# A change to a kernel

A Trainium2 kernel in raw Bass. Each change is traced through the code before it is run; then its result is given, and at the end why.

## The inputs

From the reference program:

~~~python
kernel_name = 'mk_macaron_d2_jaxref_r8_f82ae6'
~~~

The reference program's inputs, by name, type and shape:

~~~text
L0_attn_x: float32 [8, 512, 128]
L0_attn_q_w1: float32 [128, 128]
L0_attn_q_b1: float32 [128]
L0_attn_q_w2: float32 [128, 128]
L0_attn_q_b2: float32 [128]
L0_attn_k_w1: float32 [128, 128]
L0_attn_k_b1: float32 [128]
L0_attn_k_w2: float32 [128, 128]
L0_attn_k_b2: float32 [128]
L0_attn_v_w: float32 [128, 128]
L0_attn_v_b: float32 [128]
L0_attn_g_w: float32 [128, 128]
L0_attn_g_b: float32 [128]
L0_attn_p_w: float32 [128, 128]
L0_attn_p_b: float32 [128]
L0_ffn_gate_w: float32 [128, 24]
L0_ffn_gate_b: float32 [24]
L0_ffn_w1: float32 [24, 128, 512]
L0_ffn_b1: float32 [24, 512]
L0_ffn_w2: float32 [24, 512, 128]
L0_ffn_b2: float32 [24, 128]
L1_attn_wq: float32 [128, 128]
L1_attn_wk: float32 [128, 128]
L1_attn_wv: float32 [128, 128]
L1_ffn_router_w: float32 [128, 8]
L1_ffn_router_b: float32 [8]
L1_ffn_sw1: float32 [128, 256]
L1_ffn_sb1: float32 [256]
L1_ffn_sw2: float32 [256, 128]
L1_ffn_sb2: float32 [128]
L1_ffn_rw1: float32 [8, 128, 256]
L1_ffn_rb1: float32 [8, 256]
L1_ffn_rw2: float32 [8, 256, 128]
L1_ffn_rb2: float32 [8, 128]
~~~

## The kernel

This version passes the check below. Parts that the changes do not touch are left out, as marked.

~~~python
from collections import defaultdict, namedtuple
from contextlib import ExitStack
import concourse.bass as bass
import numpy as np
from concourse import mybir
F32 = mybir.dt.float32
F16 = mybir.dt.float16
I32 = mybir.dt.int32
ALU = mybir.AluOpType
ACT = mybir.ActivationFunctionType
AX = mybir.AxisListType
VECTOR, SYNC = mybir.EngineType.DVE, mybir.EngineType.SP
P = 128
D = 128
BATCHES, SEQ = 8, 512
STREAMS = 2
SB = BATCHES // STREAMS
BT = SEQ // P
NT = SB * BT
# ... lines 20 to 26 stand in the diff
HEAD_SCALE = HEAD_DIM ** -0.5
ATTN_SCALE = D ** -0.5
# ... lines 29 to 34 stand in the diff
        self.name, self.E, self.H, self.teams = name, experts, hidden, teams
        self.chunks = hidden // P
# ... lines 37 to 39 left out
        self.tiles = -(-bound // BT) * BT
# ... lines 41 to 47 stand in the diff
        return range(team * self.members, (team + 1) * self.members)
    def rows(self, team):
        return range(team * self.groups, (team + 1) * self.groups)
L0 = Layer("l0", 24, 512, 1)
L1 = Layer("l1", 8, 256, 2)
MAX_TILES = max(l.tiles * l.teams for l in (L0, L1))
assert L1.tiles <= L0.tiles and L0.teams == 1
LAYER = [L0, L0, L1, L1]
ROUNDS = len(LAYER)
MATS = ["q1", "k1", "v", "g", "q2", "k2", "p", "wq", "wq_swap", "wk", "wk_swap", "wv"]
def columns(widths):
    at, out = 0, {}
    for name, n in widths:
        out[name] = (at, at + n)
        at += n
# ... lines 63 to 74 stand in the diff
PE, SC, VE, GP, SY, DMA = "TensorE", "ScalarE", "VectorE", "GpSimd", "SyncE", "DMA"
# ... lines 76 to 78 left out
RAW_BUFFERS = 8
# ... lines 80 to 87 left out
W1_PARTS = [Ev("w1_0", 0, 0, e) for e in range(L0.E)] + [Ev("w1_1", 0, 0, u) for u in range(L1.E // L1.unit)]
# ... lines 89 to 95 stand in the diff
    return [(SY, 0.45, 0.0), (DMA, kib / 250, 2.0)]
def work(ev):
    layer = LAYER[min(ev.p, ROUNDS - 1)]
    n = layer.E * layer.nt / 1000
    unit = layer.unit
# ... lines 101 to 110 stand in the diff
        "r_soft": [[(VE, 0.6, 0.1), (SC, 1.6, 0.1)]], "r_norm": [[(VE, 0.7, 0.1)]],
# ... lines 112 to 114 left out
        "scatter": [[(GP, 1.27 * TOP_K * layer.nt, 2.2)]], "gather": [[(GP, 1.27 * TOP_K * BT, 2.4)]], "add": [[(VE, 2.4, 0.1)]],
# ... lines 116 to 122 stand in the diff
        "la_mix": [[(PE, 1.1, 0.2), (VE, 1.6, 0.1), (SY, 0.45, 0.0), (DMA, 1.5, 2.0)]], "la_moved": [[(SY, 0.45, 0.0), (DMA, 1.5, 2.0)]],
# ... lines 124 to 133 left out
        self.at, self.before, self.landings = {}, {}, {None: 0}
# ... lines 135 to 138 left out
    def take(self, user, landings=1):
        self.at[user], self.before[user] = self.free.pop(0)
        self.landings[user] = self.landings[self.before[user]] + landings
    def give(self, user):
        self.free.append((self.at[user], user))
# ... lines 144 to 147 left out
    def __init__(self, steps, rank, parent=None):
        self.steps, self.rank, self.parent, self.children = steps, rank, parent, 0
Sleep = namedtuple("Sleep", "time")
Take = namedtuple("Take", "pool users landings")
Await = namedtuple("Await", "keys")
Join = namedtuple("Join", "courses")
Run = namedtuple("Run", "ev hooks")
class Plan:
# ... lines 156 to 159 left out
        self.late_sets, self.raw = Pool(0), Pool(RAW_BUFFERS)
        self.turned, self.second, self.blocks, self.hid, self.y = Pool(4), Pool(5), Pool(5), Pool(3), Pool(2)
        self.tensor = Pool(1)
        self.now, self.count, self.events, self.done, self.waiting, self.kept = 0.0, 0, [], set(), [], STREAMS
        for rank, steps in [((-1,), self.prepare())] + [((s,), self.stream(s)) for s in range(STREAMS)]:
# ... lines 165 to 174 left out
    def spawn(self, steps, rank, parent=None):
        process = Process(steps, rank, parent)
        self.at(self.now, lambda: self.advance(process))
# ... lines 178 to 211 left out
    def give(self, pool, user):
        pool.give(user)
        self.serve(pool)
# ... lines 215 to 217 left out
    def mark(self, key):
        self.done.add(key)
        self.look()
# ... lines 221 to 250 left out
        _, _, length, ev, ended = first
# ... lines 252 to 258 left out
    def stage(self, kind, s, p, i, hooks=None):
        ev, hooks = Ev(kind, s, p, i), dict(hooks or {})
        n, reader = BANKS.get(kind, (0, None))
        users = [(ev, j) for j in range(n)]
        if n:
            yield Take(self.banks, users, 1)
        if reader:
            more = hooks.get(reader)
            def read():
                for user in users:
                    self.give(self.banks, user)
                if more:
                    more()
            hooks[reader] = read
        yield Run(ev, hooks)
    def prepare(self):
        def load(kind, s=0, i=0):
            yield from self.stage(kind, s, 0, i)
            self.mark((kind, s, i))
        def part(n):
# ... lines 279 to 287 stand in the diff
            self.spawn(load("load_x", 0, b), rank)
        for kind in ("load_const", "load_weights", "load_half", "zero"):
# ... lines 290 to 294 left out
        yield Sleep(9.0)
# ... lines 296 to 307 stand in the diff
            yield Sleep(self.now + ZERO_PACE)
# ... lines 309 to 313 left out
    def normed(self, role, s, p, b):
        norm, turn = Ev("norm_" + role, s, p, b), Ev("turn_" + role, s, p, b)
# ... lines 316 to 337 left out
        layer, turn = LAYER[p], Ev("turn_g", s, p, b)
# ... lines 339 to 353 left out
        for user in users:
# ... lines 355 to 357 left out
        user = Ev("set", s, p, b)
# ... lines 359 to 377 left out
        yield Join([self.stage(kind, s, p, b, read) for kind in ("ca_q", "ca_k", "ca_v")])
        for kind in ("ca_score", "ca_flip", "ca_out"):
# ... lines 380 to 396 left out
        layer, user = LAYER[p], Ev("set", s, p, SB)
        turn = lambda kind, hooks=None: self.stage(kind, s, p, team, hooks)
# ... lines 399 to 427 left out
        layer = LAYER[p]
        per_group = BT // layer.unit
        units = range(team * layer.units, (team + 1) * layer.units)
        rank, turn = (2 * p + s, 3, team), Ev("experts", s, p, team)
# ... lines 432 to 480 left out
        for unit in units:
# ... lines 482 to 497 left out
        yield Join([self.team(s, p, team) for team in range(LAYER[p].teams)])
# ... lines 499 to 511 left out
        yield Join([self.batch(s, p, b) for b in LAYER[min(p, ROUNDS - 1)].batches(team)])
# ... lines 513 to 523 left out
    def __init__(self, sem, order, raises, s=None):
        self.sem, self.value, self.raises = sem, {}, raises
        total = 0
        for ev in order:
# ... lines 528 to 530 left out
    def after(self, ev, j=None):
        n = self.raises[ev.kind] if j is None else j + 1
        return self, self.value[ev] + n
    def after_all(self, evs):
        return self, max(self.after(ev)[1] for ev in evs)
class Lane:
    def __init__(self, engine):
        self.do, self.passed = engine, {}
    def wait_ge(self, signal, value):
        if self.passed.get(signal, 0) < value:
            self.passed[signal] = value
            self.do.wait_ge(signal.sem, value)
class Landing:
    def __init__(self, sem, pool):
        self.sem, self.pool = sem, pool
    def after(self, user):
        return self, 16 * self.pool.landings[user]
def spans(n):
    return [slice(P * i, P * i + P) for i in range(n)]
def tiles(ap, n=BT):
# ... lines 551 to 557 stand in the diff
        def sb(name, shape, dt):
            return ctx.enter_context(nc.sbuf_tensor(name, shape, dt))
        def bank(name, shape=(P, SEQ), dt=F32):
            return ctx.enter_context(nc.psum_tensor(name, list(shape), dt))
        def slots(name, n, shape=(SEQ,), dt=F32):
            mem = sb(name, [P, n, *shape], dt)
            return [mem[:, i] for i in range(n)]
        x_res = [sb(f"x_res{s}", [P, NT, D], F32) for s in range(STREAMS)]
# ... lines 566 to 572 stand in the diff
        share = [sb(f"share{s}", [P, TOP_K, NT], F32) for s in range(STREAMS)]
        tile_expert = [sb(f"tile_expert{s}", [1, 2, MAX_TILES], I32) for s in range(STREAMS)]
# ... lines 575 to 589 stand in the diff
        route_wide = slots("route_wide", STREAMS * L1.teams, (4 * L1.E * L1.nt + L1.E // 2,))
# ... lines 591 to 594 left out
        rows_dram = [[nc.dram_tensor(f"rows{s}_{n}", [(L1.tiles if n else L0.tiles) * P, 2 * D], F16, kind="Internal").ap()
                      for n in range(L1.teams)] for s in range(STREAMS)]
        y_dram = {layer: [[nc.dram_tensor(f"y_{layer.name}{s}_{n}", [layer.tiles * P, D], F32, kind="Internal").ap()
                           for n in range(layer.teams)] for s in range(STREAMS)] for layer in (L0, L1)}
# ... lines 599 to 606 stand in the diff
            return half[:, HCOL[name][0]:HCOL[name][1]]
        def block_of(layer, e):
            return block_parts(blocks[layer][:, e * layer.block:(e + 1) * layer.block], layer.H)
# ... lines 610 to 613 left out
        def bank_of(ev, j=0):
            return banks[plan.banks.at[ev, j]]
# ... lines 616 to 620 left out
        def xn_of(role, ev):
            return xn_mem[plan.xn.at[Ev("norm_" + role, *ev[1:])]]
        def xt_of(role, ev):
            return xt_mem[plan.xt.at[Ev("turn_" + role, *ev[1:])]]
        def halves(rows):
            return rows.bitcast(F16).rearrange("p (t h d) -> p t h d", t=BT, h=2)
        def raw_of(ev):
            return plan.raw.at[Ev("w1" + ev.kind[5:], *ev[1:])]
# ... lines 629 to 645 left out
        def signal(name, engine, s=None, **raises):
            return Signal(ctx.enter_context(nc.semaphore(name)), plan.order[engine], raises, s)
# ... lines 648 to 651 left out
        class Loaded:
# ... lines 653 to 659 stand in the diff
        rows_zeroed = [[Loaded(f"rows_zeroed{s}_{n}") for n in range(L1.teams)] for s in range(STREAMS)]
# ... lines 661 to 681 left out
        rows_high = signals("rows_high", SC, turn_g=1)
# ... lines 683 to 688 left out
        w1_high = signal("w1_high", SC, split_0=1, split_1=L1.unit)
# ... lines 690 to 692 left out
        rows_low = signals("rows_low", VE, turn_g=1)
# ... lines 694 to 700 stand in the diff
        counted = signals("counted", VE, r_rank=1)
# ... lines 702 to 717 left out
        zero_made = signal("zero_made", GP, zeros=1)
        def split_of(ev):
            return Ev("split" + ev.kind[2:], *ev[1:])
        w1_splits = [split_of(ev) for ev in W1_PARTS]
        def bank_read(ev, j):
# ... lines 723 to 728 stand in the diff
                return shared_gelu[s].after(ev, j)
# ... lines 730 to 776 left out
        def before_set(lane, ev, b):
            pool, user = plan.sets_for(ev.p), Ev("set", ev.s, ev.p, b)
# ... lines 779 to 784 stand in the diff
                        lane.wait_ge(zeroed, zero_landings(s, n))
# ... lines 786 to 799 left out
        def tensor_program():
            t = Lane(nc.tensor)
            def bank_free(ev, j=0):
                old = plan.banks.before[ev, j]
                if old:
                    t.wait_ge(*bank_read(*old))
            def turn(ev, role):
                xn, bk = xn_of(role, ev), bank_of(ev)
                t.wait_ge(*norm_done[ev.s].after(Ev("norm_" + role, *ev[1:])))
                t.wait_ge(const_loaded, 16)
                bank_free(ev)
# ... lines 811 to 816 stand in the diff
                t.wait_ge(*xt_done[ev.s].after(Ev("turn_g", *ev[1:])))
                t.wait_ge(weights_loaded, 16)
# ... lines 819 to 822 left out
            def shared1(ev):
                xt = xt_of("g", ev)
                t.wait_ge(*xt_done[ev.s].after(Ev("turn_g", *ev[1:])))
                t.wait_ge(weights_loaded, 16)
# ... lines 827 to 855 left out
                t.do.matmul(bk[0:1, 0:P], ej, ccol("ident"), start=True, stop=True).then_inc(tiles_named[ev.s].sem, 1)
# ... lines 857 to 934 left out
            def layer1(ev):
                layer = LAYER[ev.p]
                H, C = layer.H, layer.chunks
                first = ev.i * layer.unit
                rows, bring = Ev("fetch", ev.s, ev.p, first // BT), Ev("bring", *ev[1:])
                X = turned_mem[plan.turned.at[rows]].bitcast(F16).rearrange("p (h t n) -> p t h n", t=BT, h=2)
                blk, hb = expert_block[plan.blocks.at[bring]], bank_of(ev)
                t.wait_ge(*fetch_landed[plan.turned.at[rows]].after(rows))
                t.wait_ge(*block_copied[ev.s].after(bring))
# ... lines 944 to 950 stand in the diff
                        t.do.matmul(out, high[:, at], xl, start=False, stop=False)
                        m = t.do.matmul(out, low[:, at], xh, start=False, stop=True)
                m.then_inc(hidden_made[ev.s].sem, 1)
            def layer2(ev):
                layer = LAYER[ev.p]
                H, C = layer.H, layer.chunks
                first = ev.i * layer.unit
                l1, bring, group = Ev("l1", *ev[1:]), Ev("bring", *ev[1:]), Ev("out", ev.s, ev.p, first // BT)
                blk, second = expert_block[plan.blocks.at[bring]], second_mem[plan.second.at[bring]]
                hid, ob = hid_mem[plan.hid.at[l1]], bank_of(group)
                t.wait_ge(*hidden_gelu[ev.s].after(l1))
                t.wait_ge(*second_landed[plan.second.at[bring]].after(bring))
                t.wait_ge(*bias_split.after(Ev("bias", 0, 0, 0)))
                bank_free(group)
                for j in range(layer.unit):
                    out = ob[:, D * ((first + j) % BT):D * ((first + j) % BT) + D]
                    select = block_parts(blk[:, j * layer.block:(j + 1) * layer.block], H)[2]
                    t.do.matmul(out, select, bcol("b2_0" if layer is L0 else "b2_1"), start=True, stop=False)
                    for c in range(C):
                        at = slice(j * H + c * P, j * H + c * P + P)
                        m = t.do.matmul(out, hid[:, at], second[:, at], start=False, stop=(c == C - 1))
# ... lines 972 to 978 stand in the diff
# ... lines 979 to 1014 left out
        def scalar_program():
            a = Lane(nc.scalar)
            def copy_turned(ev, role):
# ... lines 1018 to 1022 left out
                a.do.activation(xt, bank_of(ev)[:, :], ACT.Copy).then_inc(xt_done[ev.s].sem, 1)
# ... lines 1024 to 1031 stand in the diff
                    a.wait_ge(*attn_made[ev.s].after(Ev("ca_out", *ev[1:])))
# ... lines 1033 to 1051 left out
            def linear_soft(ev):
# ... lines 1053 to 1057 left out
                for j, mag in enumerate(mags):
                    a.wait_ge(*attn_exp[ev.s].after(ev, j))
                    a.do.activation(mag, mag, ACT.Ln, bias=ccol("one")).then_inc(attn_exp[ev.s].sem, 1)
            def causal_v(ev):
                before_set(a, ev, ev.i)
                a.wait_ge(*attn_made[ev.s].after(ev))
                a.do.activation(set_of(ev, ev.i)[0][4], bank_of(ev)[:, :], ACT.Copy).then_inc(attn_copy[ev.s].sem, 1)
            def causal_exp(ev):
                mem, small = set_of(ev, ev.i)
                a.wait_ge(*score_topped[ev.s].after(ev))
                for i, at, col in SCORE_TILES:
                    probs, _ = score_parts(mem, i)
                    e = a.do.activation(probs, bank_of(ev, at)[:, col:col + P * i + P], ACT.Exp, bias=small[:, BT + i:BT + i + 1],
                                        scale=ATTN_SCALE, accum_out=small[:, 2 * BT + i:2 * BT + i + 1])
                    e.then_inc(attn_exp[ev.s].sem, 1)
            def causal_flip(ev):
                mem, _ = set_of(ev, ev.i)
                for i, at, col in SCORE_TILES:
                    _, flipped = score_parts(mem, i)
                    a.wait_ge(*attn_made[ev.s].after(ev, last_in_bank(at)))
# ... lines 1078 to 1102 stand in the diff
                ob = bank_of(Ev("out", *ev[1:]))
                a.wait_ge(*expert_out[ev.s].after(Ev("l2", ev.s, ev.p, (ev.i + 1) * BT // layer.unit - 1)))
# ... lines 1105 to 1107 left out
                a.do.activation(y_mem[plan.y.at[ev]], ob[:, :], ACT.Copy).then_inc(y_copied[ev.s].sem, 1)
# ... lines 1109 to 1139 left out
        def vector_program():
            v = Lane(nc.vector)
            steps = [0]
            def then(m):
                m.then_inc(step.sem, 1)
                steps[0] += 1
                v.wait_ge(step, steps[0])
            def x_current(ev):
                old = x_written(ev)
                if old is None:
                    v.wait_ge(x_loaded[ev.s][ev.i], 16)
# ... lines 1151 to 1181 stand in the diff
                stats, mean_var, rstd, var, sq = sm[:, 0:24], sm[:, 24:32], sm[:, 32:36], sm[:, 36:40], sm[:, 40:44]
# ... lines 1183 to 1189 left out
                for i in range(BT):
# ... lines 1191 to 1202 stand in the diff
                elif old:
                    turn = Ev("turn_" + old.kind[-1], *old[1:])
                    v.wait_ge(*turned[old.s].after(turn))
                    if turn.kind == "turn_g":
                        v.wait_ge(*rows_high[old.s].after(turn))
                        v.wait_ge(*rows_low[old.s].after(turn))
# ... lines 1209 to 1212 left out
            def low_rows(ev):
# ... lines 1214 to 1220 stand in the diff
                E = layer.E
# ... lines 1222 to 1249 left out
            def route_top(ev):
                layer, (team, k) = LAYER[ev.p], divmod(ev.i, TOP_K)
                E = layer.E
# ... lines 1253 to 1270 left out
            def route_rank(ev):
                E = LAYER[ev.p].E
# ... lines 1273 to 1279 left out
            def route_slot(ev):
                layer = LAYER[ev.p]
                E = layer.E
# ... lines 1283 to 1292 left out
                then(v.do.tensor_tensor_scan(end, hcol("ones")[:, 0:E], need, 0.0, ALU.mult, ALU.add))
# ... lines 1294 to 1307 left out
            def route_end(ev):
                layer = LAYER[ev.p]
                E = layer.E
# ... lines 1311 to 1356 left out
            def bring_block(ev, place):
# ... lines 1358 to 1364 stand in the diff
                    v.wait_ge(*expert_out[old.s].after(Ev("l2", *old[1:])))
# ... lines 1366 to 1431 left out
            def causal_top(ev):
# ... lines 1433 to 1442 left out
                v.do.tensor_scalar(neg, top, -ATTN_SCALE, None, ALU.mult).then_inc(score_topped[ev.s].sem, 1)
# ... lines 1444 to 1457 left out
            for ev in plan.order[VE]:
# ... lines 1459 to 1466 stand in the diff
                    norm(ev)
# ... lines 1468 to 1514 left out
                    causal_out(ev)
# ... lines 1516 to 1524 stand in the diff
                if ev.p == 0 or ev.i > 0 and ev.p == LAYER.index(L1):
# ... lines 1526 to 1530 left out
                for b in LAYER[ev.p].batches(ev.i):
                    rows = rows_mem[SB * s + b].bitcast(F16)
# ... lines 1533 to 1563 left out
        def sync_program():
            y = Lane(nc.sync)
            def load(ev):
                layer = (L0, L1)[ev.i % 2]
                if ev.kind == "load_x":
                    x = x_res[ev.s][:, BT * ev.i:BT * ev.i + BT, :]
                    y.do.dma_start(x, x_view(x_in, ev.s, ev.i)).then_inc(x_loaded[ev.s][ev.i].sem, 16)
                elif ev.kind == "load_const":
                    y.do.dma_start(const[:, :], const_in).then_inc(const_loaded.sem, 16)
                elif ev.kind == "load_weights":
                    y.do.dma_start(weights[:, :], w_in).then_inc(weights_loaded.sem, 16)
# ... lines 1575 to 1593 stand in the diff
                n, groups = zeroed_groups(ev)
                y.wait_ge(*zero_made.after(Ev("zeros", 0, 0, 0)))
                dst = rows_dram[ev.s][n][groups[0] * SEQ:(groups[-1] + 1) * SEQ].rearrange("(n p a) c -> p n (a c)", p=P, a=BT)
                src = zeros.bitcast(F16).unsqueeze(1).to_broadcast([P, len(groups), BT * 2 * D])
                y.do.dma_start(dst, src).then_inc(rows_zeroed[ev.s][n].sem, 16)
# ... lines 1599 to 1631 left out
            def store_y(ev):
# ... lines 1633 to 1641 left out
                y.do.dma_start(dst, tiles(y_mem[slot])).then_inc(y_stored[slot].sem, 16)
# ... lines 1643 to 1656 left out
            for ev in plan.order[SY]:
# ... lines 1658 to 1665 stand in the diff
                    load_w1(ev, L1, w1_1)
# ... lines 1667 to 1688 left out
def constants():
# ... lines 1690 to 1704 left out
    put("rev1", (L1.E - np.arange(L1.E)).astype(f)[None, :])
# ... lines 1706 to 1718 stand in the diff
    from concourse.bass_utils import run_bass_kernel_spmd
    a = {k: np.asarray(v) for k, v in inputs.items()}
    swap = np.arange(D) ^ 1
    turn = np.arange(D).reshape(HEADS, HEAD_DIM).T.ravel()
# ... lines 1723 to 1729 left out
    for name, m in (("gate_w0", a["L0_ffn_gate_w"]), ("gate_w1", a["L1_ffn_router_w"]),
# ... lines 1731 to 1748 stand in the diff
    args.append(nc.dram_tensor("out_0_dram", (BATCHES, SEQ, D), F32, kind="ExternalOutput").ap())
# ... lines 1750 to 1752 left out
~~~

## The check

Each version is built for the chip and then run in the instruction-level simulator with its race detector on. The run must end, and the outputs must be finite and agree with the reference within bounds. A version can fail by a data race, a semaphore race, a deadlock, NaN or inf, wrong values, a read of memory that it has not written, or a refusal by the build. The simulator fills memory that was never written with NaN and refuses most reads of bytes that still belong to an earlier tile.

## Change 1, to the kernel above

~~~diff
--- before.py
+++ after.py
@@ -20,7 +20,6 @@
 TOP_K = 2
 EPS = 1e-5
 RSQRT_GUESS = 0x5F3759DF
-NEWTON_STEPS = 3
 SIGN_BIT = -0x80000000
 HEADS = 16
 HEAD_DIM = D // HEADS
@@ -29,6 +28,7 @@
 X_SCALE = 32.0
 W_SCALE = 32.0
 SEL_VALUE = 4.0
+LAST = D - 1
 LOW_ROW = 32
 class Layer:
     def __init__(self, name, experts, hidden, teams):
@@ -41,7 +41,7 @@
         self.unit = SEQ // hidden
         self.units = self.tiles // self.unit
         self.groups = self.tiles // BT
-        self.block = hidden + P // 2 + self.chunks
+        self.block = hidden + P // 2
     def team(self, b):
         return b // self.members
     def batches(self, team):
@@ -63,12 +63,14 @@
     return out, at
 WCOL, WCOLS = columns([(m, D) for m in MATS] + [
     ("gate_w0", L0.E), ("gate_w1", L1.E), ("gate_b0", L0.E), ("gate_b1", L1.E),
-    ("sw1", L1.H), ("sw2", L1.chunks * D), ("q_b1", 1), ("k_b1", 1), ("v_b", 1), ("g_b", 1), ("sb1", L1.chunks),
-    ("b1_0", L0.E * L0.chunks), ("b1_1", L1.E * L1.chunks)])
-BCOL, BCOLS = columns([("b2_0", D), ("b2_1", D), ("q_b2", D), ("k_b2", D), ("p_b", D), ("sb2", D)])
+    ("sw1", L1.H), ("sw2", L1.chunks * D), ("q_b1", 1), ("k_b1", 1), ("v_b", 1), ("g_b", 1), ("sb1", L1.chunks)])
+BCOL, BCOLS = columns([("b2_0", D), ("b2_1", D), ("q_b2", D), ("k_b2", D), ("p_b", D), ("sb2", D),
+                       ("w1_last0", L0.H), ("w1_last1", L1.H)])
+BIAS_KEPT = BCOL["w1_last0"][0]
+BIAS_PIECES = [(lo, min(lo + SEQ, end)) for start, end in ((0, BIAS_KEPT), (BIAS_KEPT, BCOLS)) for lo in range(start, end, SEQ)]
 CCOL, CCOLS = columns([("ident", P), ("heads", D), ("causal", P), ("cos", SEQ), ("sin", SEQ),
                        ("carry0", L0.E * L0.nt), ("carry1", L1.E * L1.nt), ("rev0", L0.E), ("rev1", L1.E), ("iota", 1), ("one", 1)])
-HCOL, HCOLS = columns([("ident", P), ("before", P), ("ones", P), ("select", L0.E * P)])
+HCOL, HCOLS = columns([("before", P), ("ones", P), ("select", L0.E * P), ("select_cut", L0.E * P)])
 HALF_KEPT = HCOL["select"][0]
 LATE_SETS, LATE_ROWS = 4, 1
 Ev = namedtuple("Ev", "kind s p i")
@@ -89,7 +91,7 @@
 def last_in_bank(at):
     return max(n for n, tile in enumerate(SCORE_TILES) if tile[1] == at)
 BANKS = {"turn_a": (1, SC), "turn_g": (1, SC), "score": (1, VE), "shared1": (2, SC), "shared2": (1, VE), "r_rank": (1, None),
-         "r_end": (1, None), "l1": (1, SC), "la_qk": (2, SC), "la_vg": (2, SC), "la_second": (2, None), "la_heads": (1, VE),
+         "r_end": (1, None), "l1": (1, SC), "split_0": (1, VE), "split_1": (1, VE), "la_qk": (2, SC), "la_vg": (2, SC), "la_second": (2, None), "la_heads": (1, VE),
          "la_mix": (2, VE), "la_out": (1, VE), "ca_q": (2, VE), "ca_k": (2, VE), "ca_v": (1, SC), "ca_score": (SCORE_BANKS, SC),
          "ca_flip": (SCORE_BANKS, SC), "ca_out": (1, VE)}
 def copied(kib):
@@ -101,10 +103,11 @@
     fixed = {
         "load_x": [copied(310)], "load_const": [copied(930)], "load_weights": [copied(1140)], "load_half": [copied(200)],
         "load_select": [copied(1500)],
-        "bias": [copied(400) + [(VE, 4.0, 0.1)]], "b1": [[(VE, 0.4, 0.1)]],
-        "w1_0": [copied(220)], "w1_1": [copied(220)], "split_0": [[(SC, 0.6, 0.1), (VE, 0.7, 0.1)]], "split_1": [[(SC, 0.7, 0.1), (VE, 0.8, 0.1)]],
+        "load_bias": [copied(800)], "load_cut": [copied(800)], "bias": [[(VE, 6.5, 0.1)]],
+        "w1_0": [copied(220)], "w1_1": [copied(220)], "split_0": [[(PE, 1.15, 0.2), (SC, 0.6, 0.1), (VE, 0.7, 0.1)]],
+        "split_1": [[(PE, 1.2, 0.2), (SC, 0.7, 0.1), (VE, 0.8, 0.1)]],
         "zeros": [[(GP, 0.5, 0.1)]], "zero": ev.kind == "zero" and [copied(290 * len(zeroed_groups(ev)[1]))],
-        "norm_a": [[(VE, 4.5, 0.1)]], "norm_g": [[(VE, 4.5, 0.1)]],
+        "norm_a": [[(VE, 4.0, 0.1)]], "norm_g": [[(VE, 4.0, 0.1)]],
         "turn_a": [[(PE, 0.5, 0.2), (SC, 0.55, 0.15)]], "turn_g": [[(PE, 0.5, 0.2), (SC, 1.1, 0.15), (VE, 0.7, 0.1)]],
         "score": [[(PE, 0.55, 0.2), (VE, 0.2, 0.1)]],
         "shared1": [[(PE, 1.85, 0.2), (SC, 1.3, 0.15)]], "shared2": [[(PE, 2.1, 0.2), (VE, 0.7, 0.1)]],
@@ -116,7 +119,7 @@
         "regs": [[(VE, 1.2, 0.1)], [(SY, 1.2, 0.1)]],
         "bring": [[(VE, 0.47 if unit == 1 else 0.6, 0.1)], [(SY, 0.45 * unit + 0.08, 0.0), (DMA, 1.1, 2.0)]],
         "fetch": [[(SY, 1.3, 0.0), (DMA, 1.1, 2.0)]],
-        "l1": [[(PE, 0.75, 0.22), (SC, 1.08, 0.16)]], "l2": [[(PE, 1.04 if unit == 1 else 1.09, 0.22)]], "ystore": [[(SC, 0.55, 0.15)] + copied(256)],
+        "l1": [[(PE, 0.75, 0.22), (SC, 0.62, 0.16)]], "l2": [[(PE, 1.04 if unit == 1 else 1.09, 0.22)]], "ystore": [[(SC, 0.55, 0.15)] + copied(256)],
         "la_qk": [[(PE, 1.85, 0.2), (SC, 1.3, 0.15)]], "la_vg": [[(PE, 1.85, 0.2), (SC, 1.3, 0.15)]],
         "la_second": [[(PE, 2.4, 0.2), (VE, 1.4, 0.1)]], "la_soft": [[(SC, 5.0, 0.15), (VE, 1.4, 0.1)]],
         "la_heads": [[(PE, 1.0, 0.2), (VE, 0.2, 0.1)]],
@@ -279,9 +282,9 @@
             ev = W1_PARTS[n]
             yield Take(self.raw, [ev], 1)
             yield from self.stage(*ev)
-            yield Await([("scatter", 0, 0)])
-            yield from self.stage("split" + ev.kind[2:], 0, 0, ev.i)
-            self.give(self.raw, ev)
+            yield Await(["bias"])
+            yield from self.stage("split" + ev.kind[2:], 0, 0, ev.i, {PE: lambda: self.give(self.raw, ev)})
+            self.mark(("split", n))
         rank = (-1,)
         self.spawn(self.stage("zeros", 0, 0, 0), rank)
         for b in range(SB):
@@ -296,12 +299,13 @@
         for b in range(SB):
             self.spawn(load("load_x", 1, b), rank)
         yield Sleep(15.0)
-        self.spawn(load("load_select"), rank)
-        yield Await([("scatter", 0, 0)])
-        yield Sleep(self.now + 2.0)
-        self.spawn(load("bias"), (0, 1))
-        self.spawn(self.stage("b1", 0, 0, 0), (0, 1))
+        for kind in ("load_bias", "load_cut", "load_select"):
+            self.spawn(load(kind), rank)
+        yield Await([("scatter", 0, 0), ("load_bias", 0, 0), ("load_cut", 0, 0)])
+        yield from self.stage("bias", 0, 0, 0)
+        self.mark("bias")
         yield Join(parts[RAW_BUFFERS:])
+        yield Await([("split", n) for n in range(RAW_BUFFERS)])
         self.mark("split")
         for i in range(len(ZERO_PARTS[1])):
             yield from load("zero", 1, i)
@@ -551,7 +555,7 @@
     return ap.rearrange("p (t c) -> p t c", t=n)
 def block_parts(words, hidden):
     v = words.bitcast(F16)
-    return v[:, 0:hidden], v[:, hidden:2 * hidden], v[:, 2 * hidden:2 * hidden + P], words[:, hidden + P // 2:]
+    return v[:, 0:hidden], v[:, hidden:2 * hidden], v[:, 2 * hidden:2 * hidden + P]
 def macaron_program(nc, x_in, w_in, bias_in, const_in, half_in, w1_0, w2_0, w1_1, w2_1, x_out):
     with ExitStack() as ctx:
         plan = Plan()
@@ -566,7 +570,7 @@
         weights = sb("weights", [P, WCOLS], F32)
         const = sb("const", [P, CCOLS], F32)
         half = sb("half", [P, HALF_KEPT], F16)
-        bias = sb("bias", [P, BCOLS], F16)
+        bias = sb("bias", [P, BIAS_KEPT], F16)
         blocks = {layer: sb(f"blocks_{layer.name}", [P, layer.E * layer.block], F32) for layer in (L0, L1)}
         expert_block = slots("expert_block", plan.blocks.n, (max(l.block * l.unit for l in (L0, L1)),))
         slot_index = [sb(f"slot_index{s}", [P, TOP_K, NT], I32) for s in range(STREAMS)]
@@ -575,15 +579,20 @@
         xn_mem, xt_mem = slots("xn", 2), slots("xt", 2)
         set_mem = slots("set", EARLY_SETS, (EARLY_BUFFERS, SEQ))
         zeros = set_mem[-1][:, 0]
+        startup = set_mem[1].rearrange("p n c -> p (n c)").bitcast(F16)
+        select_cut, w1_last = startup[:, 0:L0.E * P], startup[:, L0.E * P:L0.E * P + BCOLS - BIAS_KEPT]
         late = blocks[L0][:, 0:(6 * LATE_SETS + 2 * LATE_ROWS) * SEQ].rearrange("p (n c) -> p n c", c=SEQ)
         late_set_mem = [late[:, 6 * i:6 * i + 6] for i in range(LATE_SETS)]
         xn_mem += [late[:, 6 * LATE_SETS + i] for i in range(LATE_ROWS)]
         xt_mem += [late[:, 6 * LATE_SETS + LATE_ROWS + i] for i in range(LATE_ROWS)]
-        rows_mem = slots("rows_sent", STREAMS * SB)
+        rows_sent = sb("rows_sent", [P, STREAMS * SB, SEQ], F32)
+        rows_mem = [rows_sent[:, i] for i in range(STREAMS * SB)]
         score_mem = slots("scores", STREAMS, (L0.E * NT,))
         got_mem = slots("got", plan.got.n)
         turned_mem = slots("turned", plan.turned.n)
-        second_mem, hid_mem, y_mem = slots("second", plan.second.n), slots("hid", plan.hid.n), slots("y", plan.y.n)
+        second_mem, hid_mem = slots("second", plan.second.n), slots("hid", plan.hid.n)
+        y_pair = sb("y", [P, plan.y.n * SEQ], F32)
+        y_mem = [y_pair[:, i * SEQ:(i + 1) * SEQ] for i in range(plan.y.n)]
         raw_mem = hid_mem + second_mem
         norm_mem = slots("norm", 2, (48,))
         route_small = {L0: slots("route_l0", STREAMS, (2, 96)), L1: slots("route_l1", STREAMS * L1.teams, (2, 40))}
@@ -599,8 +608,10 @@
         heads_dram = [nc.dram_tensor(f"heads{i}", [HEADS, D, SEQ // HEADS], F32, kind="Internal").ap() for i in range(BATCHES)]
         def wcol(name):
             return weights[:, WCOL[name][0]:WCOL[name][1]]
+        def bias_part(lo, hi):
+            return bias[:, lo:hi] if lo < BIAS_KEPT else w1_last[:, lo - BIAS_KEPT:hi - BIAS_KEPT]
         def bcol(name):
-            return bias[:, BCOL[name][0]:BCOL[name][1]]
+            return bias_part(*BCOL[name])
         def ccol(name):
             return const[:, CCOL[name][0]:CCOL[name][1]]
         def hcol(name):
@@ -653,7 +664,7 @@
             def __init__(self, name):
                 self.sem = ctx.enter_context(nc.semaphore(name))
         x_loaded = [[Loaded(f"x_loaded{s}_{b}") for b in range(SB)] for s in range(STREAMS)]
-        const_loaded, weights_loaded, half_loaded, bias_loaded = (Loaded(n + "_loaded") for n in ("const", "weights", "half", "bias"))
+        const_loaded, weights_loaded, half_loaded, bias_loaded, cut_loaded = (Loaded(n + "_loaded") for n in ("const", "weights", "half", "bias", "cut"))
         HALF_DONE = 2 * 16
         select_loaded = {layer: Loaded(f"select_loaded_{layer.name}") for layer in (L0, L1)}
         raw_loaded = landing("raw_loaded", plan.raw)
@@ -694,7 +705,7 @@
         scores_done = signals("scores_done", VE, score=1)
         x_done = signals("x_done", VE, shared2=1, add=2, la_out=1, ca_out=1)
         bias_split = signal("bias_split", VE, bias=1)
-        b1_placed = signal("b1_placed", VE, b1=2)
+        w1_part = signal("w1_part", PE, split_0=1, split_1=1)
         w1_low = signal("w1_low", VE, split_0=1, split_1=L1.unit)
         exp_asked = signals("exp_asked", VE, r_soft=1)
         gap_made = signals("gap_made", VE, r_gap=1)
@@ -723,6 +734,8 @@
             s, kind = ev.s, ev.kind
             if kind in ("turn_a", "turn_g"):
                 return xt_done[s].after(ev)
+            if kind in ("split_0", "split_1"):
+                return w1_low.after(ev)
             if kind == "score":
                 return scores_done[s].after(ev)
             if kind == "shared1":
@@ -779,6 +792,8 @@
             old = pool.before[user]
             if old:
                 lane.wait_ge(*set_read(old))
+            elif pool.at[user] == 1:
+                lane.wait_ge(*w1_low.after_all(w1_splits))
             elif pool.at[user] == EARLY_SETS - 1:
                 for s, teams in enumerate(rows_zeroed):
                     for n, zeroed in enumerate(teams):
@@ -811,6 +826,19 @@
                 for at in spans(BT):
                     m = t.do.transpose(bk[:, at], xn[:, at], ccol("ident"))
                 m.then_inc(turned[ev.s].sem, 1)
+            def cut_last(ev, layer):
+                part = Ev("w1" + ev.kind[5:], *ev[1:])
+                bk, raw, last = bank_of(ev), raw_mem[plan.raw.at[part]], bcol("w1_last0" if layer is L0 else "w1_last1")
+                t.wait_ge(const_loaded, 16)
+                t.wait_ge(cut_loaded, 16)
+                t.wait_ge(*bias_split.after(Ev("bias", 0, 0, 0)))
+                t.wait_ge(*raw_loaded[plan.raw.at[part]].after(part))
+                bank_free(ev)
+                for i in range(layer.unit):
+                    e, at = ev.i * layer.unit + i, slice(i * layer.H, (i + 1) * layer.H)
+                    t.do.matmul(bk[:, at], ccol("ident"), raw[:, at], start=True, stop=False)
+                    m = t.do.matmul(bk[:, at], select_cut[:, P * e:P * e + P], last, start=False, stop=True)
+                m.then_inc(w1_part.sem, 1)
             def score(ev):
                 layer = LAYER[ev.p]
                 xt, bk, E = xt_of("g", ev), bank_of(ev), layer.E
@@ -944,7 +972,7 @@
                 bank_free(ev)
                 for j in range(layer.unit):
                     xh, xl = X[:, (first + j) % BT, 0, :], X[:, (first + j) % BT, 1, :]
-                    high, low, _, _ = block_parts(blk[:, j * layer.block:(j + 1) * layer.block], H)
+                    high, low, _ = block_parts(blk[:, j * layer.block:(j + 1) * layer.block], H)
                     for c, at in enumerate(spans(C)):
                         out = hb[:, j * H + c * P:j * H + c * P + P]
                         t.do.matmul(out, high[:, at], xh, start=True, stop=False)
@@ -972,7 +1000,9 @@
                 m.then_inc(expert_out[ev.s].sem, 1)
             for ev in plan.order[PE]:
                 kind = ev.kind if ev else None
-                if kind in ("turn_a", "turn_g"):
+                if kind in ("split_0", "split_1"):
+                    cut_last(ev, L0 if kind == "split_0" else L1)
+                elif kind in ("turn_a", "turn_g"):
                     turn(ev, kind[-1])
                 elif kind == "score":
                     score(ev)
@@ -1024,8 +1054,8 @@
             def high_rows(ev):
                 if ev.p > 0:
                     a.wait_ge(scattered[ev.s][ev.i], SCATTERS * ev.p)
-                high = halves(rows_mem[SB * ev.s + ev.i])[:, :, 0, :]
-                a.do.activation(high, tiles(xn_of("g", ev)), ACT.Copy, scale=X_SCALE).then_inc(rows_high[ev.s].sem, 1)
+                high = halves(rows_mem[SB * ev.s + ev.i])[:, :, 0, 0:LAST]
+                a.do.activation(high, tiles(xn_of("g", ev))[:, :, 0:LAST], ACT.Copy, scale=X_SCALE).then_inc(rows_high[ev.s].sem, 1)
             def shared1(ev):
                 before_set(a, ev, ev.i)
                 if ev.p == 3:
@@ -1078,25 +1108,18 @@
                     m = a.do.activation(flipped, bank_of(ev, at)[:, col:col + P * i + P], ACT.Copy)
                     m.then_inc(attn_copy[ev.s].sem, 1)
             def split_w1(ev, layer):
-                raw = raw_mem[raw_of(ev)]
-                a.wait_ge(*raw_loaded[raw_of(ev)].after(Ev("w1" + ev.kind[5:], *ev[1:])))
+                bk = bank_of(ev)
+                a.wait_ge(*w1_part.after(ev))
                 for i in range(layer.unit):
                     high = block_of(layer, ev.i * layer.unit + i)[0]
-                    a.do.activation(high, raw[:, i * layer.H:(i + 1) * layer.H], ACT.Copy, scale=W_SCALE).then_inc(w1_high.sem, 1)
+                    a.do.activation(high, bk[:, i * layer.H:(i + 1) * layer.H], ACT.Copy, scale=W_SCALE).then_inc(w1_high.sem, 1)
             def hidden(ev):
-                layer = LAYER[ev.p]
-                H, C = layer.H, layer.chunks
-                blk = expert_block[plan.blocks.at[Ev("bring", *ev[1:])]]
                 hid, hb = hid_mem[plan.hid.at[ev]], bank_of(ev)
                 a.wait_ge(*hidden_made[ev.s].after(ev))
                 old = plan.hid.before[ev]
                 if old:
                     a.wait_ge(*expert_out[old.s].after(Ev("l2", *old[1:])))
-                for j in range(layer.unit):
-                    b1 = block_parts(blk[:, j * layer.block:(j + 1) * layer.block], H)[3]
-                    for c in range(C):
-                        at = slice(j * H + c * P, j * H + c * P + P)
-                        m = a.do.activation(hid[:, at], hb[:, at], ACT.Gelu, bias=b1[:, c:c + 1], scale=1 / (X_SCALE * W_SCALE))
+                m = a.do.activation(hid, hb[:, :], ACT.Gelu, scale=1 / (X_SCALE * W_SCALE))
                 m.then_inc(hidden_gelu[ev.s].sem, 1)
             def copy_y(ev):
                 layer = LAYER[ev.p]
@@ -1151,31 +1174,25 @@
                 else:
                     v.wait_ge(*x_done[ev.s].after(old))
             def split_biases(ev):
-                raw, high = turned_mem, y_mem[1].bitcast(F16)
+                raw, high = turned_mem, y_pair.bitcast(F16)
                 v.do.memset(bias[:, :], 0.0)
-                v.wait_ge(bias_loaded, 32)
-                pieces = [(lo, min(lo + SEQ, BCOLS)) for lo in range(0, BCOLS, SEQ)]
-                for lo, hi in pieces:
-                    m = v.do.tensor_scalar(high[:, lo:hi], raw[lo // SEQ][:, 0:hi - lo], 1 / SEL_VALUE, None, ALU.mult)
+                v.do.memset(w1_last, 0.0)
+                v.wait_ge(bias_loaded, 16 * len(BIAS_PIECES))
+                for r, (lo, hi) in enumerate(BIAS_PIECES):
+                    m = v.do.tensor_scalar(high[:, lo:hi], raw[r][:, 0:hi - lo], 1 / SEL_VALUE, None, ALU.mult)
                 then(m)
                 low = slice(LOW_ROW, 2 * LOW_ROW)
-                for lo, hi in pieces:
-                    v.do.tensor_copy(bias[0:LOW_ROW, lo:hi], high[0:LOW_ROW, lo:hi])
-                    m = v.do.scalar_tensor_tensor(bias[low, lo:hi], raw[lo // SEQ][low, 0:hi - lo], 1 / SEL_VALUE, high[low, lo:hi],
-                                                  ALU.mult, ALU.subtract)
+                for r, (lo, hi) in enumerate(BIAS_PIECES):
+                    part = bias_part(lo, hi)
+                    v.do.tensor_copy(part[0:LOW_ROW], high[0:LOW_ROW, lo:hi])
+                    m = v.do.scalar_tensor_tensor(part[low], raw[r][low, 0:hi - lo], 1 / SEL_VALUE, high[low, lo:hi], ALU.mult, ALU.subtract)
                 m.then_inc(bias_split.sem, 1)
-            def place_b1(ev):
-                v.wait_ge(weights_loaded, 16)
-                for layer, name in ((L0, "b1_0"), (L1, "b1_1")):
-                    dst = blocks[layer][:, :].rearrange("p (e c) -> p e c", e=layer.E)[:, :, layer.block - layer.chunks:layer.block]
-                    v.do.tensor_copy(dst, wcol(name).rearrange("p (e c) -> p e c", e=layer.E)).then_inc(b1_placed.sem, 1)
             def split_w1(ev, layer):
-                raw = raw_mem[raw_of(ev)]
-                v.wait_ge(*raw_loaded[raw_of(ev)].after(Ev("w1" + ev.kind[5:], *ev[1:])))
+                bk = bank_of(ev)
                 for i in range(layer.unit):
-                    high, low, _, _ = block_of(layer, ev.i * layer.unit + i)
-                    v.wait_ge(*w1_high.after(ev, i))
-                    m = v.do.scalar_tensor_tensor(low, raw[:, i * layer.H:(i + 1) * layer.H], W_SCALE, high, ALU.mult, ALU.subtract)
+                    high, low, _ = block_of(layer, ev.i * layer.unit + i)
+                    v.wait_ge(*w1_high.after(ev))
+                    m = v.do.scalar_tensor_tensor(low, bk[:, i * layer.H:(i + 1) * layer.H], W_SCALE, high, ALU.mult, ALU.subtract)
                     m.then_inc(w1_low.sem, 1)
             def norm(ev):
                 sm, xn, x = norm_mem[plan.norms.at[ev]], xn_mem[plan.xn.at[ev]], x_res[ev.s]
@@ -1191,12 +1208,14 @@
                     m = v.do.bn_aggr(mean_var[:, 2 * i:2 * i + 2], stats[:, 6 * i:6 * i + 6])
                 then(m)
                 then(v.do.tensor_scalar(var, mean_var.rearrange("p (t v) -> p t v", v=2)[:, :, 1], EPS, None, ALU.add))
-                then(v.do.tensor_scalar(rstd.bitcast(I32), var.bitcast(I32), 1, None, ALU.logical_shift_right))
-                then(v.do.tensor_scalar(rstd.bitcast(I32), rstd.bitcast(I32), -1.0, float(RSQRT_GUESS), ALU.mult, ALU.add))
-                for _ in range(NEWTON_STEPS):
-                    then(v.do.tensor_tensor(sq, rstd, rstd, ALU.mult))
-                    then(v.do.scalar_tensor_tensor(sq, sq, -0.5, var, ALU.mult, ALU.mult))
-                    then(v.do.scalar_tensor_tensor(rstd, sq, 1.5, rstd, ALU.add, ALU.mult))
+                then(v.do.tensor_scalar(rstd.bitcast(I32), var.bitcast(I32), -0.5, float(RSQRT_GUESS), ALU.mult, ALU.add))
+                then(v.do.tensor_tensor(sq, rstd, rstd, ALU.mult))
+                then(v.do.tensor_tensor(sq, sq, var, ALU.mult))
+                then(v.do.scalar_tensor_tensor(sq, sq, -10 / 3, sq, ALU.add, ALU.mult))
+                then(v.do.scalar_tensor_tensor(rstd, sq, 5.0, rstd, ALU.add, ALU.mult))
+                then(v.do.tensor_tensor(sq, rstd, rstd, ALU.mult))
+                then(v.do.scalar_tensor_tensor(sq, sq, -0.5 * (3 / 8) ** 3, var, ALU.mult, ALU.mult))
+                then(v.do.scalar_tensor_tensor(rstd, sq, 1.5 * 3 / 8, rstd, ALU.add, ALU.mult))
                 old = plan.xn.before[ev]
                 if old and old.kind == "bring":
                     v.wait_ge(*block_copied[old.s].after(old))
@@ -1214,7 +1233,8 @@
                 rows = halves(rows_mem[SB * ev.s + ev.i])
                 v.wait_ge(*norm_done[ev.s].after(Ev("norm_g", *ev[1:])))
                 v.wait_ge(*rows_high[ev.s].after(ev))
-                m = v.do.scalar_tensor_tensor(rows[:, :, 1, :], tiles(xn_of("g", ev)), X_SCALE, rows[:, :, 0, :], ALU.mult, ALU.subtract)
+                high, low = rows[:, :, 0, 0:LAST], rows[:, :, 1, 0:LAST]
+                m = v.do.scalar_tensor_tensor(low, tiles(xn_of("g", ev))[:, :, 0:LAST], X_SCALE, high, ALU.mult, ALU.subtract)
                 m.then_inc(rows_low[ev.s].sem, 1)
             def score(ev):
                 layer = LAYER[ev.p]
@@ -1358,7 +1378,6 @@
                 layer = LAYER[ev.p]
                 blk = expert_block[plan.blocks.at[ev]]
                 v.wait_ge(*w1_low.after_all(w1_splits))
-                v.wait_ge(*b1_placed.after(Ev("b1", 0, 0, 0)))
                 v.wait_ge(select_loaded[layer], 16)
                 old = plan.blocks.before[ev]
                 if old:
@@ -1459,8 +1478,6 @@
                 kind = ev.kind if ev else None
                 if kind == "bias":
                     split_biases(ev)
-                elif kind == "b1":
-                    place_b1(ev)
                 elif kind in ("split_0", "split_1"):
                     split_w1(ev, L0 if kind == "split_0" else L1)
                 elif kind in ("norm_a", "norm_g"):
@@ -1516,9 +1533,13 @@
         def gpsimd_program():
             g = Lane(nc.gpsimd)
             def zero(ev):
+                last = rows_sent.bitcast(F16).rearrange("p n (t h d) -> p (n t) h d", t=BT, h=2)[:, :, :, LAST]
+                g.do.memset(last[:, :, 0], X_SCALE)
+                g.do.memset(last[:, :, 1], 0.0)
                 g.do.memset(zeros, 0.0).then_inc(zero_made.sem, 1)
             def scatter(ev):
                 s, sent = ev.s, [Ev("turn_g", ev.s, ev.p, b) for b in LAYER[ev.p].batches(ev.i)]
+                g.wait_ge(*zero_made.after(Ev("zeros", 0, 0, 0)))
                 g.wait_ge(*rows_high[s].after_all(sent))
                 g.wait_ge(*rows_low[s].after_all(sent))
                 g.wait_ge(*slots_ready[s].after(Ev("r_slot", *ev[1:])))
@@ -1575,19 +1596,21 @@
                 elif ev.kind == "load_half":
                     y.do.dma_start(half[:, :], half_in[:, 0:HALF_KEPT]).then_inc(half_loaded.sem, 16)
                     y.do.dma_start(first_select, half_in[:, HALF_KEPT:HALF_KEPT + P]).then_inc(half_loaded.sem, 16)
+                elif ev.kind == "load_cut":
+                    lo, hi = HCOL["select_cut"]
+                    y.do.dma_start(select_cut, half_in[:, lo:hi]).then_inc(cut_loaded.sem, 16)
+                elif ev.kind == "load_bias":
+                    for r, (lo, hi) in enumerate(BIAS_PIECES):
+                        y.do.dma_start(turned_mem[r][:, 0:hi - lo], bias_in[:, lo:hi]).then_inc(bias_loaded.sem, 16)
                 elif ev.kind == "load_select":
                     dst = blocks[layer][:, :].bitcast(F16).rearrange("p (e c) -> p e c", e=layer.E)[:, :, 2 * layer.H:2 * layer.H + P]
                     src = half_in[:, HALF_KEPT:HALF_KEPT + layer.E * P].rearrange("p (e c) -> p e c", c=P)
                     y.do.dma_start(dst, src).then_inc(select_loaded[layer].sem, 16)
-            def load_biases(ev):
-                for r, lo in enumerate(range(0, BCOLS, SEQ)):
-                    hi = min(lo + SEQ, BCOLS)
-                    y.do.dma_start(turned_mem[r][:, 0:hi - lo], bias_in[:, lo:hi]).then_inc(bias_loaded.sem, 16)
             def load_w1(ev, layer, source):
                 raw, n = plan.raw.at[ev], layer.unit
                 old = plan.raw.before[ev]
                 if old:
-                    y.wait_ge(*w1_low.after(split_of(old)))
+                    y.wait_ge(*w1_part.after(split_of(old)))
                 src = source[ev.i * n:ev.i * n + n].rearrange("e d h -> d e h")
                 y.do.dma_start(raw_mem[raw].rearrange("p (e h) -> p e h", e=n), src).then_inc(raw_loaded[raw].sem, 16)
             def zero_rows(ev):
@@ -1658,8 +1681,6 @@
                 kind = ev.kind if ev else None
                 if kind and kind.startswith("load_"):
                     load(ev)
-                elif kind == "bias":
-                    load_biases(ev)
                 elif kind == "w1_0":
                     load_w1(ev, L0, w1_0)
                 elif kind == "w1_1":
@@ -1706,13 +1727,15 @@
     put("iota", r[:, None])
     put("one", 1)
     h = np.zeros((P, HCOLS), np.float16)
-    h[:, HCOL["ident"][0]:HCOL["ident"][1]] = np.eye(P)
     h[:, HCOL["before"][0]:HCOL["before"][1]] = r[:, None] < r[None, :]
     h[:, HCOL["ones"][0]:HCOL["ones"][1]] = 1
     sel = np.zeros((P, L0.E, P), np.float16)
     for e in range(L0.E):
         sel[e, e, :] = sel[LOW_ROW + e, e, :] = SEL_VALUE
     h[:, HCOL["select"][0]:HCOL["select"][1]] = sel.reshape(P, -1)
+    cut = -sel
+    cut[:, :, LAST] = 0
+    h[:, HCOL["select_cut"][0]:HCOL["select_cut"][1]] = cut.reshape(P, -1)
     return c, h
 def kernel(**inputs):
     import concourse.bacc as bacc
@@ -1731,18 +1754,17 @@
                     ("gate_b0", a["L0_ffn_gate_b"][None, :]), ("gate_b1", a["L1_ffn_router_b"][None, :]), ("sw1", a["L1_ffn_sw1"]),
                     ("sw2", a["L1_ffn_sw2"].reshape(L1.chunks, P, D).transpose(1, 0, 2).reshape(P, -1)),
                     ("q_b1", a["L0_attn_q_b1"][:, None]), ("k_b1", a["L0_attn_k_b1"][:, None]), ("v_b", a["L0_attn_v_b"][turn][:, None]),
-                    ("g_b", a["L0_attn_g_b"][turn][:, None]), ("sb1", a["L1_ffn_sb1"].reshape(L1.chunks, P).T),
-                    ("b1_0", a["L0_ffn_b1"].reshape(-1, P).T), ("b1_1", a["L1_ffn_rb1"].reshape(-1, P).T)):
+                    ("g_b", a["L0_attn_g_b"][turn][:, None]), ("sb1", a["L1_ffn_sb1"].reshape(L1.chunks, P).T)):
         w[:, WCOL[name][0]:WCOL[name][1]] = m
     rows = np.zeros((P, BCOLS), np.float32)
     for name, m in (("b2_0", a["L0_ffn_b2"]), ("b2_1", a["L1_ffn_rb2"]),
                     ("q_b2", a["L0_attn_q_b2"][turn][None, :]), ("k_b2", a["L0_attn_k_b2"][turn][None, :]), ("p_b", a["L0_attn_p_b"][None, :]),
-                    ("sb2", a["L1_ffn_sb2"][None, :])):
+                    ("sb2", a["L1_ffn_sb2"][None, :]), ("w1_last0", a["L0_ffn_w1"][:, LAST]), ("w1_last1", a["L1_ffn_rw1"][:, LAST])):
         for at in (0, LOW_ROW):
             rows[at:at + m.shape[0], BCOL[name][0]:BCOL[name][1]] = m
     c, h = constants()
-    arrays = {"x": a["L0_attn_x"], "w": w, "bias_rows": rows, "const": c, "half": h, "w1_0": a["L0_ffn_w1"], "w2_0": a["L0_ffn_w2"],
-              "w1_1": a["L1_ffn_rw1"], "w2_1": a["L1_ffn_rw2"]}
+    arrays = {"x": a["L0_attn_x"], "w": w, "bias_rows": rows, "const": c, "half": h, "w1_0": np.concatenate([a["L0_ffn_w1"][:, :LAST], a["L0_ffn_b1"][:, None]], axis=1), "w2_0": a["L0_ffn_w2"],
+              "w1_1": np.concatenate([a["L1_ffn_rw1"][:, :LAST], a["L1_ffn_rb1"][:, None]], axis=1), "w2_1": a["L1_ffn_rw2"]}
     arrays = {f"in_{k}_dram": np.ascontiguousarray(v) for k, v in arrays.items()}
     nc = bacc.Bacc("TRN2", target_bir_lowering=False, num_devices=1)
     args = [nc.dram_tensor(k, v.shape, mybir.dt.from_np(v.dtype), kind="ExternalInput").ap() for k, v in arrays.items()]
~~~

### Trace

1. Hunks in order.
- `NEWTON_STEPS` goes and `LAST = 127` comes. `block` loses `chunks` words: L0 580→576, L1 322→320.
- WCOL loses `b1_0` and `b1_1`. BCOL gains `w1_last0` (512) and `w1_last1` (256). `BIAS_KEPT` and `BIAS_PIECES` are new. HCOL loses `ident` and gains `select_cut`.
- BANKS gives `split_0` and `split_1` one bank each, read last by VectorE.
- The plan gets `load_bias`, `load_cut` and a compute-only `bias`; splits wait on "bias"; raw slots are freed at PE.
- `select_cut` and `w1_last` sit in `set_mem[1]`; `rows_sent` and `y_pair` become whole tensors.
- Semaphores `cut_loaded` and `w1_part` come; `b1_placed` goes. `before_set` has a new branch for slot 1.
- `cut_last` is new on PE. High and low rows stop at column 127. Splits read PSUM. `hidden` is one activation.
- `norm` iterates differently. GpSimd sets the last column. Host arrays change.

2. Algebra. Is dropping feature 127 legal? xn is mean-free, so x127 = −Σ x_d, and Σ_{d<127} x_d(w_d − w_127) equals the full product. The host puts b1 in row 127. The sent column 127 is high = 32, low = 0. `layer1` adds high·xl and low·xh after high·xh, so row 127 gives (high+low)·32 = 32·32·b1. The activation scale 1/1024 returns b1. No gamma appears among the printed arguments or the norm lines. No token's result comes from padding slots.

3. `cut_last`. The output is identᵀ·raw = raw, plus `select_cut`ᵀ·last. Column m of expert e's block has −4 in rows e and 32+e for m < 127, and 0 for m = 127. `w1_last` row e holds fp16(w/4) and row 32+e the remainder, so −w_127 is added everywhere except row 127. Each matmul has matching operand dtypes (fp32/fp32, fp16/fp16). For L1, i=0 writes columns 0:256 and i=1 writes 256:512. The second `start=True` clears the bank's bits only after group 0 has had its last matmul, and bits are not data. N is at most 512.

4. Bias pieces. BIAS_KEPT = 768, BCOLS = 1536. Pieces: (0,512), (512,768), (768,1280), (1280,1536). That is four, matching the four `turned_mem` slots and a wait for 64. None straddles 768, so `bias_part` is exact. `y_pair` holds 2·512·2 = 2048 fp16 columns, above 1536. The low operands all start at partition 32. The memsets come before `then(m)`, so the later partial writes are ordered after them.

5. Does the enlarged use of y slot 0 collide? `copy_y` waits `expert_out`, whose `layer2` waits `bias_split`, which fires on the last reader of `high`. Closed for both slots. The fetch guard on `turned_mem` stands in left-out lines; the earlier arrangement had the same VectorE reader of the first two of these buffers, signalled by `bias_split`.

6. PSUM hand-over. PE raises `w1_part`; ScalarE waits for it and reads; VectorE waits `w1_high.after(ev)`, the full count (2 for split_1), so it never reads while ScalarE reads the bank. The next owner waits `w1_low.after(ev)` through `bank_read`. The bank therefore has one engine at a time. VectorE takes one PSUM input and one SBUF input and writes fp16 to SBUF, which is legal.

7. Raw buffers. The only reader is now PE, and `load_w1` waits `w1_part` of the old part. Later use as hid or second storage: `hidden` comes behind `layer1`, behind `block_copied`, behind `w1_low.after_all`. The wait before the second-weight DMA is left out. Its former barrier against split readers, `w1_low`, still implies PE has finished, if that is the barrier.

8. Plan cycle? The first eight parts load, then await "bias"; bias awaits scatter (0,0), `load_bias` and `load_cut`, each marked as (kind,0,0). Parts from the ninth on need raw slots, freed by the PE hooks of earlier parts once bias is marked. `prepare` marks "bias" before its Join, so no cycle arises. "split" is marked only after all: the Join covers 8 to 27, the Await covers 0 to 7.

9. Slot 1 of the sets: `before_set` waits for all `w1_low`. Could a set be needed before scatter (0,0)? Attention needs `q_b2` and similar rows of `bias`, which the earlier version loaded only after that scatter, so attention came later already. The shared expert needs `sb2` too. Round 0's experts need every split through `bring_block`. Final `w1_low` implies PE has read `select_cut` and `w1_last`. EARLY_SETS and `first_select` are left out; an overlap of slot 1 with `zeros` would need EARLY_SETS = 2, which no printed line shows.

10. Size of slot 1: `startup` needs 3072 + 768 = 3840 fp16, so four buffers of 1024 suffice. The late sets use 26·512 = 13312 words of `blocks[L0]`, now 24·576 = 13824. Fits. `expert_block` is 640 wide, covering 576 and 2·320. Total space shrinks.

11. Row constants. `rows_sent` as fp16 is [P,8,1024]; (n t) merges with stride 256, count 32; index 127 picks the last element of each h. ScalarE and VectorE now write 0:127 only, so the unordered memset shares no byte with them. `scatter` waits `zero_made`, raised by the third memset. Each Q7 core takes its share of consecutive instructions in turn, so when all cores have finished the third, the first two are written. Both `rows_sent.bitcast` and `y_pair.bitcast` act on the tensor object rather than a slice; the printed code elsewhere mostly slices first, so whether the builder allows it is not shown.

12. Norm. Guess: magic − 0.5·bits, computed in fp32 and within a few tens of bits, about 3.4% error. With t = v·y², r = y(t² − 10/3·t + 5), which is 8/3 at t = 1. Next, r·(9/16 − 0.5·(3/8)³·v·r²) equals (3/8)r·(1.5 − 0.5·v·(3r/8)²). Correct; the error goes 3.4% → about 1e-4 → about 1e-8. Each step is followed by `then`.

13. Removed waits: `b1_placed` guarded only the bias columns that are gone, and `raw_loaded` moved to PE. `hidden` covers all 512 columns, since unit·H = 512 in both layers. `hcol("ident")` has no printed user.

14. Weighing. No fault is established. The riskiest new access is `set_mem[1]` holding start-up constants, closed by `lane.wait_ge(*w1_low.after_all(w1_splits))`. What remains is the bitcast on a tensor object and the left-out aliases. The forecast is a pass.

Verdict before the run: it passes the check (chance of passing: 80 in 100).

### Result

The version passed the check. It also gave the right result on a Trainium2 chip.

## Why change 1 passed

A near version failed with a data race:

~~~text
PsumBankConflict: PSUM bank conflict (core 0): DVE READ(bank2) and the earlier Activation READ(bank2) both use PSUM bank 2, partitions 0-31, and nothing orders them: the earlier instruction is Activation instruction #31 and engine DVE is only synchronized with Activation instructions through #30.
Prior Instruction I-12307 : ACT Activation out=[dt.float16@blocks_l1_set+640:[[5120, 128], [1, 256]]] in=[dt.float32@bank2_set+256:[[512, 128], [1, 256]], 0, 32, 0] func=ActivationFunctionType.Copy  update:S[w1_high]++1
[cut]
~~~

From that version to this one:

~~~diff
--- before.py
+++ after.py
@@ -285,4 +285,5 @@
             yield Await(["bias"])
             yield from self.stage("split" + ev.kind[2:], 0, 0, ev.i, {PE: lambda: self.give(self.raw, ev)})
+            self.mark(("split", n))
         rank = (-1,)
         self.spawn(self.stage("zeros", 0, 0, 0), rank)
@@ -305,4 +306,5 @@
         self.mark("bias")
         yield Join(parts[RAW_BUFFERS:])
+        yield Await([("split", n) for n in range(RAW_BUFFERS)])
         self.mark("split")
         for i in range(len(ZERO_PARTS[1])):
@@ -1190,5 +1192,5 @@
                 for i in range(layer.unit):
                     high, low, _ = block_of(layer, ev.i * layer.unit + i)
-                    v.wait_ge(*w1_high.after(ev, i))
+                    v.wait_ge(*w1_high.after(ev))
                     m = v.do.scalar_tensor_tensor(low, bk[:, i * layer.H:(i + 1) * layer.H], W_SCALE, high, ALU.mult, ALU.subtract)
                     m.then_inc(w1_low.sem, 1)
~~~

The place that could break most easily is the shared PSUM bank of `split_1`. `L1.unit` is 2, so ScalarE reads the bank twice, columns 0:256 then 256:512, raising `w1_high` once each time, while VectorE reads the same bank to form `low`. The rule is in the Trainium skill's PSUM page and in the message: two engines must not touch one bank and quadrant at the same time, two reads included.

The passing line is `v.wait_ge(*w1_high.after(ev))`. With no `j`, `after` adds `raises`, which is 2, so both ScalarE reads have finished before VectorE's first. For `split_0` the count is 1 and both forms are the same.

The near version waited `w1_high.after(ev, i)`, which at i = 0 asks for only the first copy. Its message fits: Activation I-12307 reads `bank2_set+256` and writes `blocks_l1_set+640` (320 words as fp16, the second expert of the pair). It is instruction #31, and DVE is synchronized only through #30. The DVE instruction is not named; likely it is the i = 0 `scalar_tensor_tensor`.

At the other edges, `w1_part` places both readers behind PE, and `bank_read` returns `w1_low.after(ev)` for the next owner. The near version was not run on the chip; there the skill page reports read-against-read collisions as errors.

The trace in hindsight. The forecast was right. Step 6 decided it: it gives the full count of 2 for `split_1` and concludes that VectorE never reads beside ScalarE, which is the protection the near version lacked. Step 14 nevertheless ranked `set_mem[1]` as the riskiest access, ahead of this bank. Steps 5, 7 and 9 leaned on left-out lines: the fetch guard, the wait before the second-weight DMA, and the values of EARLY_SETS and `first_select`. The result settles that `bitcast` on a whole tensor object builds, as step 11 doubted, and that no alias there upset the checked run.

To carry over. When an SBUF source shared by ScalarE and VectorE becomes a PSUM bank, check that one engine's wait covers all of the other's reads of that bank, not just the read of the same columns.
